# A change to a kernel

A Trainium2 kernel in Tile. Each change is traced through the code before it is run; then its result is given, and at the end why.

## The inputs

From the reference program:

~~~python
kernel_name = 'mk_gnn_preln_d1_gnn_r8_1a2732'
def setup_inputs(seed: int=0):
    np.random.seed(seed)
    _w = jnp.asarray
    def _rec_inputs():
        import jax
        import jax.numpy as jnp
        _gk = jax.random.key(seed)
        x = -0.0001394 + 0.9999 * jax.random.normal(jax.random.fold_in(_gk, 1), (6250, 768), jnp.float32)
        src = jax.random.randint(jax.random.fold_in(_gk, 2), (100000,), 0, 6250, jnp.int32)
        dst = jax.random.randint(jax.random.fold_in(_gk, 3), (100000,), 0, 6250, jnp.int32)
        _o = jnp.argsort(dst, stable=True)
        src = src[_o]
        dst = dst[_o]
        return (x, src, dst)
    x, src, dst = _rec_inputs()
    def _L0_gnn_setup():
        import jax, jax.numpy as jnp
        import numpy as np
        N = 6250
        E = 200000
        IN_DIM = 768
        HID = 256
        OUT_DIM = 768
        HEADS = 4
        NEG_SLOPE = 0.2
        def gat_conv(x, src, dst, W, a_src, a_dst, bias, heads):
            n = x.shape[0]
            h = (x @ W).reshape(n, heads, -1)
            alpha_s = (h * a_src[None]).sum(-1)
            alpha_d = (h * a_dst[None]).sum(-1)
            e = jax.nn.leaky_relu(alpha_s[src] + alpha_d[dst], NEG_SLOPE)
            m = jax.ops.segment_max(e, dst, num_segments=n)
            e = jnp.exp(e - m[dst])
            denom = jax.ops.segment_sum(e, dst, num_segments=n)
            alpha = e / (denom[dst] + 1e-16)
            out = jax.ops.segment_sum(h[src] * alpha[:, :, None], dst, num_segments=n)
            return out.reshape(n, -1) + bias
        key = jax.random.key(seed)
        ks = jax.random.split(key, 12)
        C1 = HID // HEADS
        x = jax.random.normal(ks[0], (N, IN_DIM), dtype=jnp.float32)
        edge_index = jax.random.randint(ks[1], (2, E), 0, N, dtype=jnp.int64)
        sc = lambda f: 1.0 / np.sqrt(f)
        W1 = jax.random.normal(ks[2], (IN_DIM, HEADS * C1), jnp.float32) * sc(IN_DIM)
        a_src1 = jax.random.normal(ks[3], (HEADS, C1), jnp.float32) * sc(C1)
        a_dst1 = jax.random.normal(ks[4], (HEADS, C1), jnp.float32) * sc(C1)
        b1 = jnp.zeros((HEADS * C1,), jnp.float32)
        W2 = jax.random.normal(ks[5], (HID, HID), jnp.float32) * sc(HID)
        a_src2 = jax.random.normal(ks[6], (1, HID), jnp.float32) * sc(HID)
        a_dst2 = jax.random.normal(ks[7], (1, HID), jnp.float32) * sc(HID)
        b2 = jnp.zeros((HID,), jnp.float32)
        Wm1 = jax.random.normal(ks[8], (HID, HID), jnp.float32) * sc(HID)
        bm1 = jnp.zeros((HID,), jnp.float32)
        Wm2 = jax.random.normal(ks[9], (HID, OUT_DIM), jnp.float32) * sc(HID)
        bm2 = jnp.zeros((OUT_DIM,), jnp.float32)
        return {'x': x, 'edge_index': edge_index, 'W1': W1, 'a_src1': a_src1, 'a_dst1': a_dst1, 'b1': b1, 'W2': W2, 'a_src2': a_src2, 'a_dst2': a_dst2, 'b2': b2, 'Wm1': Wm1, 'bm1': bm1, 'Wm2': Wm2, 'bm2': bm2}
    _L0_gnn_all = _L0_gnn_setup()
    _L0_gnn_in = {k: v for k, v in _L0_gnn_all.items() if k in ('W1', 'a_src1', 'a_dst1', 'b1', 'W2', 'a_src2', 'a_dst2', 'b2', 'Wm1', 'bm1', 'Wm2', 'bm2')}
    del _L0_gnn_all
    return {'x': x, 'src': src, 'dst': dst, 'L0_gnn_W1': _L0_gnn_in['W1'], 'L0_gnn_a_src1': _L0_gnn_in['a_src1'], 'L0_gnn_a_dst1': _L0_gnn_in['a_dst1'], 'L0_gnn_b1': _L0_gnn_in['b1'], 'L0_gnn_W2': _L0_gnn_in['W2'], 'L0_gnn_a_src2': _L0_gnn_in['a_src2'], 'L0_gnn_a_dst2': _L0_gnn_in['a_dst2'], 'L0_gnn_b2': _L0_gnn_in['b2'], 'L0_gnn_Wm1': _L0_gnn_in['Wm1'], 'L0_gnn_bm1': _L0_gnn_in['bm1'], 'L0_gnn_Wm2': _L0_gnn_in['Wm2'], 'L0_gnn_bm2': _L0_gnn_in['bm2']}
~~~

## The kernel

This version passes the check below. Parts that the changes do not touch are left out, as marked.

~~~python
from contextlib import ExitStack
from types import SimpleNamespace
import concourse.bass as bass
import concourse.tile as tile
from concourse import mybir
from concourse.bass import ds
from concourse.masks import make_identity
from concourse._compat import with_exitstack
F32 = mybir.dt.float32
BF16 = mybir.dt.bfloat16
I32 = mybir.dt.int32
AF = mybir.ActivationFunctionType
ALU = mybir.AluOpType
AX = mybir.AxisListType
P = 128
N = 6250
E = 100000
IN_DIM = 768
HID = 256
OUT_DIM = 768
SLOPE = 0.2
EPS = 1e-5
BIG = 1e30
NT = -(-N // P)
NQ = 4 * NT
TPG = 4
NG = NQ
LEAD = 0
EP = NG * TPG * P
NET = NG * TPG
FIRST = LEAD // P
LAST = -(-(LEAD + E) // P)
NU = NG // 2
AHEAD = 8
PAD_DST = 1 << 20
LIMIT = 20.0
TPC = 8
CH = P * TPC
NCH = EP // CH
SOON = [NT - m for m in (3, 10, 23, 22, 11, 15, 23, 17, 8, 24, 18, 11, 24, 19, 12, 20, 15, 21, 16, 18, 16, 14, 13, 6, 9, 6, 7, 5, 4, 2)]
SOON_GROUP = [11, 17, 23, 29, 36, 42, 48, 54, 60, 66, 72, 79, 85, 91, 97, 103, 109, 115, 121, 128, 134, 140, 146, 152, 158, 164, 171, 177, 183, 189]
SOON_AT = {2 * g + 1: i for i, g in enumerate(SOON_GROUP)}
SOON_FROM, SOON_FIRST, SOON_AWAY = min(SOON), 12, {43: 1, 44: 2, 45: 2, 46: 2, 47: 3, 48: 2}
BARE = 9
SCORES_AT = {4: (0, 1), 5: (2,), 6: (3,), 7: (4,), 8: (5,)}
PART = 8
TURNED = frozenset({0, 1, *range(26, 31), 32, 34, 36, 38, 40, 41, 43, 44, 46, 47})
SHORT = NG - 28
NEXT = [NT - m for m in (8, 7, 7, 6, 6, 5, 5, 4, 4, 3)]
# ... lines 50 to 59 stand in the diff
    n = -(-(NT - there) // PART)
    cuts = [there + (NT - there) * k // n for k in range(n + 1)]
    return list(zip(cuts, cuts[1:]))
SOON_DOES = {}
for i, at in enumerate(SOON_GROUP):
    todo = [(2 * i + t, k) for t in range(2) for k in range(len(portions(SOON[i])))]
    for j, (k, part) in enumerate(todo):
        g = at - 1 - len(todo) + j
        SOON_DOES.setdefault(g - 1, []).append(("hits", k, part))
        SOON_DOES.setdefault(g, []).append(("missing", k, part))
        if part == len(portions(SOON[i])) - 1:
            SOON_DOES.setdefault(g + 1, []).append(("out", k, part))
            SOON_DOES.setdefault(at, []).append(("whole", k, part))
    SOON_DOES.setdefault(max(at - 5 - len(todo), 0), []).append(("sources", i, 0))
SOON_ORDER = ("whole", "out", "missing", "hits", "sources")
UP_AT = {4 * u + 11: u for u in range(NU - 16)}
UP_AT.update(zip((338, 341, 344, 348, 351, 355, 358, 362, 366, 370, 373, 377, 380, 384), range(NU - 16, NU - 2)))
STEPS_AT = {t: [8 * t + 19 + k for k in (1, 2, 5, 8, 11, 14)] for t in range(NT - 2)}
STEPS_AT.update({NT - 10: [332, 333, 336, 339, 342, 344], NT - 9: [339, 340, 343, 345, 348, 351],
                 NT - 8: [345, 346, 349, 352, 355, 358], NT - 7: [352, 353, 356, 359, 361, 364],
                 NT - 6: [359, 360, 362, 365, 368, 371], NT - 5: [367, 368, 370, 373, 375, 378],
                 NT - 4: [374, 375, 377, 379, 381, 383], NT - 3: [381, 382, 383, 384, 385, 386]})
@with_exitstack
def kernel_body(
    ctx: ExitStack,
    tc: tile.TileContext,
    x: bass.AP,
    xT: bass.AP,
    src_cols: bass.AP,
    dst_cols: bass.AP,
    dst_rows: bass.AP,
    src_rows: bass.AP,
    W1: bass.AP,
    a1: bass.AP,
    b1: bass.AP,
    W2: bass.AP,
    W2T: bass.AP,
    A2: bass.AP,
    b2: bass.AP,
    Wm1: bass.AP,
    bm1: bass.AP,
    Wm2: bass.AP,
    bm2: bass.AP,
    out: bass.AP,
):
    nc = tc.nc
    KI = IN_DIM // P
    KH = HID // P
    def pool(name, bufs, **kw):
        return ctx.enter_context(tc.tile_pool(name=name, bufs=bufs, **kw))
    const = pool("const", 1)
    dram = pool("dram", 1, space=bass.MemoryType.DRAM)
    edges_stack = ExitStack()
    ps = edges_stack.enter_context(tc.tile_pool(name="ps", bufs=2, space=bass.MemoryType.PSUM))
    def bcast(src, n, off=0):
        return bass.AP(tensor=src.tensor, offset=src.offset + off, ap=[[0, P], [1, n]])
    nc.scalar.preload_act_table_set("natural_log_exp_and_others")
    ident = const.tile([P, P], F32, name="ident")
    make_identity(nc, ident)
    iota = const.tile([P, P], F32, name="iota")
    nc.gpsimd.iota(iota, pattern=[[1, P]], base=0, channel_multiplier=0,
                   allow_small_or_imprecise_dtypes=True)
    pidx = const.tile([P, 1], F32, name="pidx")
    nc.gpsimd.iota(pidx, pattern=[[0, 1]], base=0, channel_multiplier=1,
                   allow_small_or_imprecise_dtypes=True)
    nid = const.tile([P, NT], F32, name="nid")
    nc.gpsimd.iota(nid, pattern=[[P, NT]], base=0, channel_multiplier=1,
                   allow_small_or_imprecise_dtypes=True)
    wbase = const.tile([P, NU, 2 * TPG], F32, name="wbase")
    nc.gpsimd.iota(wbase, pattern=[[64, NU], [0, 2 * TPG]], base=-32, channel_multiplier=0,
                   allow_small_or_imprecise_dtypes=True)
    both_ps = ps.tile([P, 4 * P], F32, name="iota_ps", bufs=1)
    iota_ps, nid_ps = both_ps[:, :P], both_ps[:, P:P + NT]
    eps_c = const.tile([P, 1], F32, name="eps_c")
    nc.vector.memset(eps_c, EPS)
    less = const.tile([P, 1], F32, name="less")
    nc.gpsimd.iota(less, pattern=[[0, 1]], base=0, channel_multiplier=-1,
                   allow_small_or_imprecise_dtypes=True)
    idle = const.tile([P, 4 * P], BF16, name="idle")
    nc.vector.memset(idle, 0.0)
    ones_c = const.tile([P, 1], F32, name="ones_c")
    nc.vector.memset(ones_c, 1.0)
    keep = const.tile([P, 2], F32, name="keep")
    nc.vector.memset(keep, 1.0)
    for k, q in ((0, 1), (0, 2), (1, 3), (1, 0)):
        nc.vector.memset(keep[32 * q:32 * q + 32, k:k + 1], 0.0)
    src_i = const.tile([P, NET], I32, name="src_i")
    dst_f = const.tile([P, NET], F32, name="dst_f")
    dst_i = const.tile([P, NET], I32, name="dcol")
    dcol = dst_i.bitcast(F32)
    dmod_d = dram.tile([NCH, CH], BF16, name="dmod_d")
    flags = const.tile([P, 4], F32, name="flags")
    heads = {1: 4, 2: 1}
    RW = {1: 4 * (HID // 4 + 1), 2: HID + 2}
    TW = {1: RW[1] + 9, 2: RW[2] + 5}
    table, sd = {}, {}
    for layer, H in heads.items():
        table[layer] = dram.tile([NT * P, TW[layer]], F32, name=f"table{layer}")
        sd[layer] = const.tile([P, NT, 2 * H], F32, name=f"sd{layer}")
    def with_scores(ps, wp, W, WT, A, K, H, name):
        loaded = weights_in(wp, WT, A, K, H, name)
        w = wp.tile([P, K, HID + 2 * H], F32, name=name)
        nc.sync.dma_start(w[:, :, :HID], W.rearrange("(k p) f -> p k f", p=P))
        scores_in(ps, w, *loaded, K, H)
        return w
    def weights_in(wp, WT, A, K, H, name):
        a = wp.tile([P, KH, 2 * H], F32, name=f"{name}a")
        nc.scalar.dma_start(a, A.rearrange("(j p) h -> p j h", p=P))
        wt = wp.tile([P, KH, K * P], F32, name=f"{name}T")
        nc.sync.dma_start(wt, WT.rearrange("(j p) f -> p j f", p=P))
        return wt, a
    def scores_in(ps, w, wt, a, K, H, tag="e", bufs=None):
        nc.vector.tensor_copy(w[:, :, HID:], scores(ps, wt, a, K, H, tag, bufs))
    def scores(ps, wt, a, K, H, tag, bufs):
        p = ps.tile([P, K, 2 * H], F32, name="aps", tag=tag, **({"bufs": bufs} if bufs else {}))
        for k in range(K):
            for j in range(KH):
                nc.tensor.matmul(p[:, k], wt[:, j, k * P:(k + 1) * P], a[:, j],
                                 start=(j == 0), stop=(j == KH - 1))
        return p
    def in_parts(eng, parts, f, a, b):
        eng.tensor_copy(parts[0], f)
        eng.tensor_sub(a, f, parts[0])
        eng.tensor_copy(parts[1], a)
        eng.tensor_sub(b, a, parts[1])
        eng.tensor_copy(parts[2], b)
    def runs(n):
        return [(a, b) for a, b in ((0, n // 16 * 16), (n // 16 * 16, n)) if a < b]
    def load_x(xp, i):
        n = min(P, N - i * P)
        t = xp.tile([P, IN_DIM], F32, name="xt", tag="xt")
        if n < P:
            nc.vector.memset(t, 0.0)
        for a, b in runs(n):
            nc.sync.dma_start(t[a:b], x[i * P + a:i * P + b])
        return t, n
    def powers(e1, e2, s):
        nc.scalar.activation(e1, s, AF.Exp)
        nc.scalar.activation(e2, s, AF.Exp, scale=SLOPE)
    def heads_row(row):
        return row[:, :RW[1]].rearrange("p (h c) -> p h c", h=4)
    def edge_places(ones):
        nc.sync.dma_start(src_i, src_cols)
        yield
        soonest = sorted(range(len(SOON)), key=SOON.__getitem__)
        for i in range(0, len(SOON), 2):
            for k in soonest[i:i + 2]:
                soon_places(k)
            yield
        ones, = ones
        dri = ones.tile([NCH, CH], I32, name="dri")
        nc.sync.dma_start(dst_i, dst_cols)
        yield
        nc.sync.dma_start(dri, dst_rows)
        yield
        each_src = each_sources(ones)
        yield
        yield
        each_places(each_src)
        for layer in bT:
            with nc.allow_non_contiguous_dma(reason="256 numbers"):
                nc.sync.dma_start(bT[layer], {1: b1, 2: b2}[layer].rearrange("(k p) -> p k", p=P))
            yield
        b = ones.tile([P, OUT_DIM // P], F32, name="b")
        with nc.allow_non_contiguous_dma(reason="768 numbers"):
            nc.sync.dma_start(b, bm2.rearrange("(p k) -> p k", p=P))
        yield
        drm = ones.tile([NCH, CH], BF16, name="drm")
        nc.scalar.activation(dst_f, dst_i, AF.Copy)
        yield
        for d, to in ((dst_i, dcol), (dri, drm)):
            nc.vector.tensor_scalar(d, d, PAD_DST | P - 1, None, ALU.bitwise_and)
            yield
            nc.scalar.activation(to, d, AF.Copy)
            yield
        nc.sync.dma_start(dmod_d, drm)
        bp = ones.tile([P, 3, OUT_DIM // P], BF16, name="bp")
        rest = ones.tile([P, 2, OUT_DIM // P], F32, name="brest")
        in_parts(nc.vector, [bp[:, k] for k in range(3)], b, rest[:, 0], rest[:, 1])
        yield
        with nc.allow_non_contiguous_dma(reason="768 numbers"):
            nc.sync.dma_start(bm2_d.rearrange("s (p k) -> p s k", p=P), bp)
    bT = {layer: const.tile([P, KH], F32, name=f"bT{layer}") for layer in (1, 2)}
    gp = edges_stack.enter_context(tc.tile_pool(name="gathered", bufs=21))
    keptp = edges_stack.enter_context(tc.tile_pool(name="kept", bufs=1))
    kept = [keptp.tile([P, TW[1]], F32, name=f"kept{t}") for t in range(NT)]
    bm2_d = dram.tile([3, OUT_DIM], BF16, name="bm2_d")
    def rows_in(layer, skip=0):
        for _ in range(skip):
            gp.tile([P, 2, max(TW.values())], F32, name="G")
        return gp.tile([P, 2, max(TW.values())], F32, name="G")[:, :, :TW[layer]]
    soon_i = const.tile([P, len(SOON), 2], I32, name="soon_i")
    soon_ok = const.tile([P, len(SOON), 2], F32, name="soon_ok")
    soon_d = dram.tile([len(SOON), P, 2 * TW[1]], F32, name="soon_d")
    at_first = []
    soon_G, soon_of, soon_p, soon_hit, soon_m = {}, {}, {}, {}, {}
    soon_pair = {i: pair for pair, i in SOON_AT.items()}
    renewed = set()
    def soon_places(i):
        of = src_i[:, 2 * soon_pair[i]:2 * soon_pair[i] + 2]
        nc.vector.tensor_scalar(soon_ok[:, i], of, float(SOON[i] * P), None, ALU.is_lt)
        nc.vector.tensor_tensor(soon_i[:, i], of, soon_ok[:, i], ALU.mult)
    def soon_rows(there, firstp):
        for i in range(len(SOON)):
            if SOON[i] == there:
                if len(at_first) < SOON_FIRST:
                    soon_G[i] = firstp.tile([P, 2, TW[1]], F32, name="soon_G")
                    at_first.append(i)
                else:
                    soon_G[i] = rows_in(1)
                for t in range(2):
                    nc.gpsimd.indirect_dma_start(
                        out=soon_G[i][:, t], out_offset=None, in_=table[1][:there * P],
                        in_offset=bass.IndirectOffsetOnAxis(ap=soon_i[:, i, t:t + 1], axis=0))
    def soon_away(n):
        for i in list(soon_G)[:n]:
            nc.sync.dma_start(soon_d[i], soon_G.pop(i).rearrange("p t c -> p (t c)"))
    def soon_back(i, skip):
        G = rows_in(1, skip)
        nc.sync.dma_start(G.rearrange("p t c -> p (t c)"), soon_d[i])
        return G
    def soon_sources(pool, i):
        soon_of[i] = pool.tile([P, 2 * P], I32, name="soon_of", bufs=3)
        nc.sync.dma_start(soon_of[i], bcast(src_rows, 2 * P, 2 * P * soon_pair[i]))
    def soon_hits(pool, k, part):
        i, t = divmod(k, 2)
        a, b = portions(SOON[i])[part]
        soon_hit[k, part] = pool.tile([P, PART, P], F32, name="soon_hit", bufs=3)
        nc.vector.tensor_tensor(
            soon_hit[k, part][:, :b - a],
            soon_of[i][:, t * P:(t + 1) * P].unsqueeze(1).to_broadcast([P, b - a, P]),
            nid_ps[:, a:b].unsqueeze(2).to_broadcast([P, b - a, P]), ALU.is_equal)
    def soon_missing(k, part):
        there, hit = SOON[k // 2], soon_hit.pop((k, part))
        a, b = portions(there)[part]
        if part == 0:
            soon_p[k] = ps.tile([P, TW[1]], F32, name="missing1", tag="missing", bufs=1)
        assert not any(T in renewed for T in range(a, b)), (k, part)
        for T in range(a, b):
            nc.tensor.matmul(soon_p[k], hit[:, T - a], kept[T], start=(T == there),
                             stop=(T == NT - 1))
    def soon_out(pool, k):
        soon_m[k] = pool.tile([P, TW[1]], F32, name="soon_m", bufs=3)
        nc.scalar.activation(soon_m[k], soon_p.pop(k), AF.Copy)
    def soon_whole(G, k):
        i, t = divmod(k, 2)
        row = G[soon_pair[i]][:, t]
        nc.vector.scalar_tensor_tensor(row, row, soon_ok[:, i, t:t + 1], soon_m.pop(k),
                                       ALU.mult, ALU.add)
    each_both = const.tile([32 + EACH, EACH_SLOTS, EACH_LOAD], I32, name="each_at")
    each_at = {1: each_both[:EACH], 2: each_both[32:]}
    eachp = edges_stack.enter_context(tc.tile_pool(name="each", bufs=2))
    each_G, each_regs = {}, {}
    def each_sources(pool):
        each_src = pool.tile([32 + EACH, EACH_SLOTS * EACH_ROWS], I32, name="each_src")
        for i, g in enumerate(EACH_GROUP):
            for p in (i, 32 + i):
                nc.sync.dma_start(each_src[p:p + 1, :2 * P], src_rows[2 * g:2 * g + 1])
        return each_src
    def each_places(each_src):
        for layer, at in each_at.items():
            r = slice(32 * layer - 32, 32 * layer - 32 + EACH)
            for rows, to in ((at[:, :2 * P // EACH_ROWS], each_src[r, :2 * P // EACH_ROWS * EACH_ROWS]),
                             (at[:, 2 * P // EACH_ROWS:], each_src[r, 2 * P // EACH_ROWS * EACH_ROWS:2 * P])):
                k = to.shape[1] // rows.shape[1] if rows.shape[1] else 0
                if k:
                    nc.vector.tensor_scalar(rows[:, :, :k], to.rearrange("p (s n) -> p s n", n=k),
                                            float(TW[layer]), None, ALU.mult)
    def each_rows(layer, g, half):
        W = TW[layer]
        for i, at in enumerate(EACH_GROUP):
            s = g - (at - 1 - EACH_SLOTS)
            if not 0 <= s < EACH_SLOTS:
                continue
            n = min(EACH_ROWS, 2 * P - s * EACH_ROWS)
            if half == 0:
                if s == 0:
                    each_G[i] = eachp.tile([P, 2, max(TW.values())], F32, name="each_G")[:, :, :W]
                regs = [nc.sync.alloc_register(f"each_{layer}_{i}_{s}_{j}")
                        for j in range(EACH_LOAD)]
                nc.sync.load(regs, each_at[layer][i:i + 1, s, :len(regs)])
                each_regs[i] = regs
            flat = table[layer].rearrange("n w -> (n w)").unsqueeze(0)
            for j in range(half * (n // 2), n if half else n // 2):
                t, p = divmod(s * EACH_ROWS + j, P)
                place = nc.sync.snap(each_regs[i][j], donate=True, min_val=0, max_val=(NT * P - 1) * W)
                nc.sync.dma_start(each_G[i][p:p + 1, t], flat[:, ds(place, W)])
    next_i = const.tile([P, len(NEXT), 2], I32, name="next_i")
    next_ok = const.tile([P, len(NEXT), 2], F32, name="next_ok")
    next_d = dram.tile([len(NEXT), P, 2, TW[2]], F32, name="next_d")
    next_G, next_of, next_p, next_hit, next_m = {}, {}, {}, {}, {}
    next_pair = {i: pair for pair, i in NEXT_AT.items()}
    def next_places(i):
        of = src_i[:, 2 * next_pair[i]:2 * next_pair[i] + 2]
        nc.vector.tensor_scalar(next_ok[:, i], of, float(NEXT[i] * P), None, ALU.is_lt)
        nc.vector.tensor_tensor(next_i[:, i], of, next_ok[:, i], ALU.mult)
    def next_rows():
        for i, there in enumerate(NEXT):
            next_G[i] = rows_in(2)
            for t in range(2):
                nc.gpsimd.indirect_dma_start(
                    out=next_G[i][:, t], out_offset=None, in_=table[2][:there * P],
                    in_offset=bass.IndirectOffsetOnAxis(ap=next_i[:, i, t:t + 1], axis=0))
    def next_away():
        for i in range(len(NEXT)):
            nc.sync.dma_start(next_d[i], next_G.pop(i))
    def next_back(i, skip):
        G = rows_in(2, skip)
        nc.sync.dma_start(G, next_d[i])
        return G
    def next_sources(pool, i):
        next_of[i] = pool.tile([P, 2 * P], I32, name="next_of", bufs=1)
        nc.sync.dma_start(next_of[i], bcast(src_rows, 2 * P, 2 * P * next_pair[i]))
    def next_hits(pool, i, t):
        m = NT - NEXT[i]
        next_hit[i, t] = pool.tile([P, NT - NEXT_FROM, P], F32, name="next_hit", bufs=2)
        nc.vector.tensor_tensor(
            next_hit[i, t][:, :m],
            next_of[i][:, t * P:(t + 1) * P].unsqueeze(1).to_broadcast([P, m, P]),
            nid_ps[:, NEXT[i]:].unsqueeze(2).to_broadcast([P, m, P]), ALU.is_equal)
    def next_missing(i, t):
        there, hit = NEXT[i], next_hit.pop((i, t))
        next_p[i, t] = ps.tile([P, TW[2]], F32, name="missing2", tag="missing", bufs=1)
        for T in range(there, NT):
            nc.tensor.matmul(next_p[i, t], hit[:, T - there], kept[T][:, :TW[2]], start=(T == there),
                             stop=(T == NT - 1))
    def next_out(pool, i, t):
        next_m[i, t] = pool.tile([P, TW[2]], F32, name="next_m", bufs=2)
        nc.scalar.activation(next_m[i, t], next_p.pop((i, t)), AF.Copy)
    def next_whole(G, i, t):
        row = G[next_pair[i]][:, t]
        nc.vector.scalar_tensor_tensor(row, row, next_ok[:, i, t:t + 1], next_m.pop((i, t)),
                                       ALU.mult, ALU.add)
# ... lines 393 to 408 left out
    with tc.tile_pool(name="w1p", bufs=1) as wp, tc.tile_pool(name="x1", bufs=6) as xp, \
            tc.tile_pool(name="wk1", bufs=3) as wk, \
            tc.tile_pool(name="first", bufs=SOON_FIRST) as firstp, ExitStack() as passing:
        halfp = passing.enter_context(tc.tile_pool(name="half", bufs=2))
        ones = []
        xs, xTs, means, cents, rs = {}, {}, {}, {}, {}
        def fetch_x(i):
            xs[i], _ = load_x(xp, i)
# ... lines 417 to 498 left out
        def warm(n):
            for _ in range(n):
# ... lines 501 to 514 left out
        pieces = edge_places(ones)
# ... lines 516 to 522 left out
        for i in range(NT):
# ... lines 524 to 556 left out
            if i == 2 * BARE - 1:
                passing.close()
                ones.append(passing.enter_context(tc.tile_pool(name="once", bufs=1)))
# ... lines 560 to 574 left out
    def prepare(wk, layer, H):
        win = wk.tile([P, NG + 4, 3 * H], BF16, name="win")
        own = wk.tile([P, NT, H], F32, name="own")
        with tc.tile_pool(name=f"prep{layer}", bufs=1) as tmp:
# ... lines 579 to 615 left out
    def rest(n):
        k = 0
        while k < (1 if at_end else n):
            k += 1
            yield 1
# ... lines 621 to 629 left out
    def layer_edges(layer, H, node, pre, matched, pre_pool):
        C = HID // H
        with tc.tile_pool(name=f"eg{layer}", bufs=6) as eg, \
                tc.tile_pool(name=f"hw{layer}", bufs=8 if layer == 1 else 14) as hwp, \
                tc.tile_pool(name=f"sum{layer}", bufs=4) as sums, \
                tc.tile_pool(name=f"sm{layer}", bufs=4) as sm:
# ... lines 636 to 687 left out
            def ranges(t):
                for u in (2 * t, 2 * t + 1):
                    a, b = both(u)
                    yield u, u % 2 * 8, a, b
# ... lines 692 to 700 left out
            def met(t):
                (_, _, a, _), (_, at, _, b) = ranges(t)
# ... lines 703 to 781 left out
            def advance(g, half=0):
# ... lines 783 to 791 left out
                for _ in range(2 if NG - 4 <= g < NG - 2 else 1):
# ... lines 793 to 822 left out
            def last_pairs():
                idle_ps = ps.tile([P, 4 * P], F32, name="idle_ps", tag="parts", bufs=1)
                def stay_warm(n):
                    for _ in range(n):
# ... lines 827 to 931 left out
    with tc.tile_pool(name="w2p", bufs=1) as wp, tc.tile_pool(name="wk2", bufs=2) as wk:
# ... lines 933 to 935 left out
        class Node1:
# ... lines 937 to 948 left out
            def steps(self, t, sum_, most=None, last=None):
                C = HID // 4
                if most is None:
                    if not at_end:
                        yield from rest(10 if t < NT - 5 else 2)
# ... lines 954 to 964 left out
                yield from rest(4)
# ... lines 966 to 969 left out
                yield from rest(4)
# ... lines 971 to 977 left out
        with tc.tile_pool(name="pre1", bufs=1) as pre:
# ... lines 979 to 981 left out
    with tc.tile_pool(name="wmp", bufs=1) as wp, tc.tile_pool(name="x3", bufs=4) as xp, \
            tc.tile_pool(name="wk3", bufs=2) as wk, tc.tile_pool(name="pre2", bufs=1) as pre:
# ... lines 984 to 990 left out
        bad_i = const.tile([1, 1], I32, name="bad_i")
# ... lines 992 to 1024 left out
        class Node2:
# ... lines 1026 to 1031 left out
            def prefetch(self, t):
                for i in (t - 1, t) if t == NT - 2 else (t - 1,) if 0 < t < NT - 2 else ():
                    self.fetch(i)
                if t == 3:
                    with tc.tile_pool(name="ok", bufs=1) as ok:
# ... lines 1037 to 1047 left out
            def steps(self, t, sum_, most=None, last=None):
# ... lines 1049 to 1056 left out
                yield 1
# ... lines 1058 to 1063 left out
                yield 1
# ... lines 1065 to 1069 left out
                yield 1
# ... lines 1071 to 1090 left out
                if t == NT - 2:
                    yield 1
                for j in range(KH):
                    product(y_ps, 0, j)
                yield 1
# ... lines 1096 to 1098 left out
                if t == NT - 2:
                    yield 1
                product(y_ps, 1, 1)
                yield 1
# ... lines 1103 to 1109 left out
def general(ctx, tc, v):
# ... lines 1111 to 1116 left out
    with ExitStack() as own:
        def pool(name, bufs, **kw):
            return own.enter_context(tc.tile_pool(name=name, bufs=bufs, **kw))
# ... lines 1120 to 1133 left out
        dstf_d = gdram.tile([NCH, CH], F32, name="dstf_d")
        ends = keepp.tile([P, 2], F32, name="ends")
        with tc.tile_pool(name="gonce", bufs=1) as ones:
            dri = ones.tile([NCH, CH], I32, name="gdri")
            nc.sync.dma_start(dri, v["dst_rows"])
            drf = ones.tile([NCH, CH], F32, name="gdrf")
            nc.vector.tensor_copy(drf, dri)
            nc.sync.dma_start(dstf_d, drf)
            nc.vector.tensor_reduce(ends[:NCH, 0:1], drf, AX.X, ALU.min)
            far = ones.tile([NCH, CH], F32, name="gfar")
            nc.vector.tensor_scalar(far, drf, float(N), -float(PAD_DST), ALU.is_ge, ALU.mult)
            real = ones.tile([NCH, CH], F32, name="greal")
            nc.vector.tensor_add(real, drf, far)
            nc.vector.tensor_reduce(ends[:NCH, 1:2], real, AX.X, ALU.max)
        ends_i = keepp.tile([P, 2], I32, name="ends_i")
        nc.vector.tensor_copy(ends_i[:NCH], ends[:NCH])
        ends_t = keepp.tile([P, 2], I32, name="ends_t")
        nc.vector.tensor_scalar(ends_t[:NCH], ends_i[:NCH], 7, None, ALU.arith_shift_right)
        lohi_d = gdram.tile([NCH, 2], I32, name="lohi_d")
        nc.sync.dma_start(lohi_d, ends_t[:NCH])
        lohi = keepp.tile([1, NCH, 2], I32, name="lohi")
        nc.sync.dma_start(lohi, bass.AP(tensor=lohi_d.tensor, offset=lohi_d.offset,
                                        ap=[[0, 1], [2, NCH], [1, 2]]))
# ... lines 1157 to 1171 left out
        def chunk(layer, H, c, b):
            C = HID // H
            idx = sm.tile([P, TPC], I32, name="idx")
            nc.sync.dma_start(idx, v["src_cols"][:, ds(c * TPC, TPC)])
            di = sm.tile([P, TPC], I32, name="di")
            nc.sync.dma_start(di, v["dst_cols"][:, ds(c * TPC, TPC)])
# ... lines 1178 to 1201 left out
            drow = wk.tile([P, CH], F32, name="drow", tag="drow")
            nc.scalar.dma_start(drow, bcast(dstf_d[ds(c, 1)], CH))
# ... lines 1204 to 1209 left out
            mask = wk.tile([P, 2, CH], F32, name="mask", tag="mask")
            pen = wk.tile([P, 2, CH], BF16, name="pen", tag="pen")
# ... lines 1212 to 1218 left out
            junk = wk.tile([P, CH], F32, name="junk", tag="junk")
            for h in range(H):
                S = wk.tile([P, CH], F32, name="S", tag="S")
                nc.sync.dma_start(S, bcast(s_d, CH, h * CH))
# ... lines 1223 to 1278 left out
        def edges(layer, H):
            with tc.For_i(0, NCH) as c:
# ... lines 1281 to 1348 left out
def kernel(**inputs):
# ... lines 1350 to 1364 left out
    arrays = {
# ... lines 1366 to 1369 left out
        "dst_cols": np.ascontiguousarray(dst.reshape(-1, P).T),
        "dst_rows": dst.reshape(NCH, CH),
# ... lines 1372 to 1383 left out
    args.append(nc.dram_tensor("out_0", (N, OUT_DIM), F32, kind="ExternalOutput").ap())
# ... lines 1385 to 1388 left out
~~~

## The check

Each version is built for the chip and then run in the instruction-level simulator with its race detector on. The run must end, and the outputs must be finite and agree with the reference within bounds. A version can fail by a data race, a semaphore race, a deadlock, NaN or inf, wrong values, a read of memory that it has not written, or a refusal by the build. The simulator fills memory that was never written with NaN and refuses most reads of bytes that still belong to an earlier tile. Tile gives a tile its slot at its first write; tiles of one tag take their slots in the order in which the code first writes them, while other ready work may be reordered; a deadlock over slots is found when the kernel is built. The race detector takes semaphore waits and drains, with what follows from them, as order. Queue order serves between TensorE's matmuls and transposes, except in the row-tile case below; on another engine it does not order a compute instruction's write after an earlier compute instruction's read, whatever the distance. It also counts as data races, when nothing orders them, two engines on one PSUM bank and 32-partition quadrant, reads included; two matmuls from different row tiles of one tiling mode into one bank and quadrant; and two Pool instructions in which different Q7 cores both read or both write the same 16 partitions, the cores being counted from each operand's start partition. A wait on an engine's compute instruction covers its earlier compute instructions. Most reads of SBUF or PSUM bytes last written under another tensor's name are refused, padding included.

## Change 1, to the kernel above

~~~diff
--- before.py
+++ after.py
@@ -50,10 +50,10 @@
 NEXT_GROUP = [16 * i + 11 for i in range(len(NEXT))]
 NEXT_AT = {2 * g + 1: i for i, g in enumerate(NEXT_GROUP)}
 NEXT_FROM = min(NEXT)
-EACH_GROUP = [68, 130, 191]
+EACH_GROUP = [44, 87, 130, 172]
 EACH = len(EACH_GROUP)
 EACH_AT = {2 * g: i for i, g in enumerate(EACH_GROUP)}
-EACH_ROWS = 4
+EACH_ROWS = 6
 EACH_SLOTS = -(-2 * P // EACH_ROWS)
 EACH_LOAD = 4 if EACH_ROWS <= 4 else 8
 def portions(there):
~~~

### Trace

1. The diff has one hunk.
- `EACH_GROUP` goes from 3 to 4 entries, so `EACH` goes from 3 to 4. This touches the partition counts of `each_both` and `each_src`, the keys of `EACH_AT`, and the tag `each_G` in pool `each` (bufs=2).
- `EACH_ROWS` goes from 4 to 6. `EACH_SLOTS` goes from 64 to ceil(256/6) = 43, and `EACH_LOAD` from 4 to 8. This touches the shape of `each_both`, the register count, `nc.sync.load` and the `ds` DMAs.

2. Shapes. `each_both` was [35, 64, 4] and becomes [36, 43, 8] I32, 1376 bytes per partition. `each_at[1]` is partitions 0..3 and `each_at[2]` is partitions 32..35. Both starts are unchanged and sit on quadrant boundaries. `each_src` becomes [36, 258]. The growth is a few hundred bytes.

3. `each_sources`. The line `nc.sync.dma_start(each_src[p:p + 1, :2 * P], src_rows[2 * g:2 * g + 1])` runs for g = 44, 87, 130, 172, reading rows 88, 174, 260, 344. `soon_sources` offsets by `2 * P * soon_pair[i]`, which gives rows of 256 values and NG·TPG·P/256 = 392 rows. Row 344 is inside. Columns 0..255 are written on partitions 0..3 and 32..35, and columns 256..257 are not.

4. `each_places`, the only printed writer of `each_both`. Here 2·P // 6 = 42.
- First pair: `rows = at[:, :42]` has shape [4, 42, 8], and `to = each_src[r, :252]`. k = 252 // 42 = 6. The write is `rows[:, :, :k]`, so lanes 0..5 of slots 0..41.
- Second pair: `rows = at[:, 42:]` has shape [4, 1, 8], and `to = each_src[r, 252:256]`. k = 4, so lanes 0..3 of slot 42 are written.

Does it read the unwritten columns 256..257 of `each_src`? The slices end at 252 and at `2 * P`, so it does not. Lanes 6..7 of slots 0..41 and lanes 4..7 of slot 42 get no write. Before the change k was 256 // 64 = 4 = `EACH_LOAD`, the second pair was empty, and every lane was written.

5. The reader, in `each_rows` at half 0:
`regs = [... for j in range(EACH_LOAD)]`
`nc.sync.load(regs, each_at[layer][i:i + 1, s, :len(regs)])`
`len(regs)` is now 8, while n = min(6, 256 − 6s).
- First trip: i = 0, at = 44, so s = g − (44 − 1 − 43) = g. At g = 0, s = 0, the load reads partition 0, bytes 0..31. Bytes 0..23 were written and bytes 24..31 were not.
- Middle trip: s = 20 reads bytes 640..671, of which 664..671 are unwritten.
- Last trip: s = 42 reads bytes 1344..1375, of which only 1344..1359 are written.

Does any line fill these lanes first? `each_both` is a `const.tile` with no memset at its creation, and `each_places` stops at `:k`. In the printed code every load therefore reads bytes never written. The calls to `each_rows` are in the parts left out. The Trainium skill does not say how a register load treats such bytes.

6. Are the garbage registers used? `snap(each_regs[i][j], ...)` runs for j in range(0, n//2) and then range(n//2, n). That is 0..2 and 3..5 for n = 6, and 0..1 and 2..3 for n = 4. Only written lanes become DMA offsets, so the garbage never reaches an address or an output. The fault of step 5 is the read itself, not a NaN or a wrong value.

7. Registers. Each load allocates 8, and `donate=True` is applied to 6 of them (4 on the last slot). That leaves 42·2 + 4 = 88 names never snapped per group, 352 per layer. Previously all 4 were donated. Whether these count against a limit depends on the builder's register allocation, which the printed code does not settle. A refusal is possible but does not follow from the lines.

8. Coverage of `each_G`. `divmod(s * 6 + j, P)`: s = 0 gives rows 0..5, s = 21 gives 126, 127 in t = 0 and then 0..3 in t = 1, and s = 42 gives 252..255. All 256 rows are written exactly once, and index 6s + j matches column 6s + j of `each_src`.

9. Windows and slots. The range of g is at − 44 .. at − 2, giving 0..42, 43..85, 86..128 and 128..170. Group 0 starts at g = 0, so s = 0 exists provided the unseen loop begins there. At g = 128, i = 2 (s = 42) and i = 3 (s = 0) overlap, with separate `each_regs[i]` and unique register names. Tile 3 takes the slot of tile 1, whose group 87 lies well before 128, so two slots suffice.

10. Pair clashes. The `EACH_AT` keys 88, 174, 260, 344 are even. The `SOON_AT` and `NEXT_AT` keys are 2g + 1, odd. No pair is claimed twice.

11. Weighing. Indices, coverage and slots close. A register refusal (step 7) would come first but rests on unknown builder behaviour. The read of unwritten lanes (step 5) is present on every schedule, from the first load at layer 1, s = 0. A pass would need the simulator to tolerate it, since the values go unused. The forecast is a failure by a read of memory never written.

Verdict before the run: it reads memory that it has not written, or goes out of bounds (chance of passing: 33 in 100).

### Result

The version read memory that it had not written, or went out of bounds.

~~~text
RuntimeError: Attempt to read data for sbuf tensor each_at_162 (id: 75) accessed memory that's partially uninitialized
~~~

## Trying a fix

Step 5 found this fault. The message's `each_at_162` is the tile that `each_both` names `each_at`, and "partially uninitialized" fits lanes 6..7, or 4..7 in slot 42, of an eight-lane load. One memset covers both layers' views and keeps the load width.

~~~diff
--- before.py
+++ after.py
@@ -308,4 +308,5 @@
                                        ALU.mult, ALU.add)
     each_both = const.tile([32 + EACH, EACH_SLOTS, EACH_LOAD], I32, name="each_at")
+    nc.vector.memset(each_both, 0)
     each_at = {1: each_both[:EACH], 2: each_both[32:]}
     eachp = edges_stack.enter_context(tc.tile_pool(name="each", bufs=2))
~~~

Every lane of partitions 0..35 is written before `each_places` overwrites the useful ones, and Tile orders memset, offsets and loads by their shared bytes. No space or register is added. The failed run already got past the build, so slots and register counts are probably accepted. The remaining risk is a later fault in the four new windows or the left-out callers, which the first bad load could have hidden. Chance of passing: 87 in 100.

The patched version passed the check.

The run confirms that unwritten lanes of `each_both` were the fault, and that the build and the simulator accept the four groups; the patched version was not run on a chip. The memset only quiets the check: every register that `snap` takes holds the same offset as before. It gives up nothing of the change, at the price of one more write that `each_places` must follow. Another printed place where a mend might go is the load in `each_rows`, if it can be kept to the `n` lanes that `each_places` fills; that was not run.

## Why change 1 failed

The rule comes from the message: a register load is refused if part of its range was never written, even where the values there go unused. Before the change k = 256 // 64 = 4 equalled `EACH_LOAD`, so every load read only written lanes. By the printed code only the checker objects: the load stays inside the tile, and `snap(each_regs[i][j], ...)` takes j < n, written lanes; on a chip, not run.

The trace in hindsight. The forecast was right. Step 5 decided it, setting the 8-lane load against the lanes that step 4 found written; both hold. The result settles step 11's doubt: the simulator refuses the read although the values go unused. It settles step 7 too: the build accepted the 8 registers per load, since the run reached the simulator, and the patched version keeps them. Step 3 inferred the shape of `src_rows` from an offset. Step 9 rested on left-out calls to `each_rows` and on the left-out consumers of `each_G`; the patched version keeps those windows and the two slots, and passes in the simulator.

To carry over. When a constant change makes a padded width such as `EACH_LOAD` exceed the count actually filled, compare the slice each reader takes with the slice the writer fills, the short last slot included. The simulator refuses most reads of unwritten padding, a register load's included, even where the values are never used.
